# Weights cast to bf16 by DMA straight from DRAM, and a packed bf16 constant table loaded in two parts

A Trainium2 kernel in raw Bass, reviewed for correctness before it was run.

## The reference

~~~python
import numpy as np
import jax
import jax.numpy as jnp
def _softmax(x, axis=-1):
    return jax.nn.softmax(x, axis=axis)
def _gelu(x):
    return jax.nn.gelu(x, approximate=True)
def _silu(x):
    return jax.nn.silu(x)
def _sigmoid(x):
    return jax.nn.sigmoid(x)
def _layernorm(x, axis=-1, eps=1e-05):
    m = jnp.mean(x, axis=axis, keepdims=True)
    v = jnp.var(x, axis=axis, keepdims=True)
    return (x - m) / jnp.sqrt(v + eps)
def _scatter_add(tgt, idx, src, axis=0):
    return tgt.at[idx].add(src)
def _segment_sum(src, seg, n):
    return jax.ops.segment_sum(src, seg, n)
kernel_name = 'mk_adaln_ffn_d1_seqx_r8_2e0ff6'
def setup_inputs(seed: int=0):
    np.random.seed(seed)
    _w = jnp.asarray
    def _rec_inputs():
        import jax
        import jax.numpy as jnp
        _rk = jax.random.key(seed)
        x = -0.000125 + 0.9999 * jax.random.normal(jax.random.fold_in(_rk, 1), (128, 32, 512), jnp.float32)
        _lenS = 32 - jax.random.randint(jax.random.fold_in(_rk, 7), (128,), 0, max(1, 32 // 4) + 1, jnp.int32)
        _lenS2 = 32 - jax.random.randint(jax.random.fold_in(_rk, 8), (128,), 0, max(1, 32 // 4) + 1, jnp.int32)
        itok_B_3_7 = jax.random.randint(jax.random.fold_in(_rk, 11), (128,), 3, 8, jnp.int32)
        return (x, itok_B_3_7)
    x, itok_B_3_7 = _rec_inputs()
    def _L0_cond_setup():
        import jax, jax.numpy as jnp
        import numpy as np
        RANK = 16
        ALPHA = 16.0
        SCALING = ALPHA / RANK
        N_ADAPTERS = 8
        IN_F = 512
        OUT_F = 512
        BATCH = 4
        SEQ = 256
        key = jax.random.key(seed)
        kx, ka, kb, ki = jax.random.split(key, 4)
        x = jax.random.normal(kx, (BATCH, SEQ, IN_F), dtype=jnp.float32)
        A = jax.random.normal(ka, (N_ADAPTERS, OUT_F, RANK), dtype=jnp.float32) * 0.02
        B = jax.random.normal(kb, (N_ADAPTERS, RANK, IN_F), dtype=jnp.float32) * 0.02
        adapter_ids = jax.random.randint(ki, (BATCH,), 0, N_ADAPTERS, dtype=jnp.int32)
        return {'x': x, 'A': A, 'B': B, 'adapter_ids': adapter_ids}
    _L0_cond_all = _L0_cond_setup()
    _L0_cond_in = {k: v for k, v in _L0_cond_all.items() if k in ('A', 'B')}
    del _L0_cond_all
    def _L0_ffn_setup():
        import jax, jax.numpy as jnp
        import numpy as np
        D_MODEL = 512
        D_FF = 1376
        def _dequant_matmul(x, w_int, s):
            w = w_int.astype(jnp.float32) * s
            return x @ w.T
        key = jax.random.key(seed)
        ks = jax.random.split(key, 7)
        x = jax.random.normal(ks[0], (4, 256, D_MODEL), dtype=jnp.float32)
        gate_w = jax.random.randint(ks[1], (D_FF, D_MODEL), -128, 128, dtype=jnp.int32)
        up_w = jax.random.randint(ks[2], (D_FF, D_MODEL), -128, 128, dtype=jnp.int32)
        down_w = jax.random.randint(ks[3], (D_MODEL, D_FF), -128, 128, dtype=jnp.int32)
        gate_s = jax.random.uniform(ks[4], (D_FF, 1), dtype=jnp.float32) * 0.01
        up_s = jax.random.uniform(ks[5], (D_FF, 1), dtype=jnp.float32) * 0.01
        down_s = jax.random.uniform(ks[6], (D_MODEL, 1), dtype=jnp.float32) * 0.01
        return {'x': x, 'gate_w': gate_w, 'gate_s': gate_s, 'up_w': up_w, 'up_s': up_s, 'down_w': down_w, 'down_s': down_s}
    _L0_ffn_all = _L0_ffn_setup()
    _L0_ffn_in = {k: v for k, v in _L0_ffn_all.items() if k in ('gate_w', 'gate_s', 'up_w', 'up_s', 'down_w', 'down_s')}
    del _L0_ffn_all
    return {'x': x, 'itok_B_3_7': itok_B_3_7, 'L0_cond_A': _L0_cond_in['A'], 'L0_cond_B': _L0_cond_in['B'], 'L0_ffn_gate_w': _L0_ffn_in['gate_w'], 'L0_ffn_gate_s': _L0_ffn_in['gate_s'], 'L0_ffn_up_w': _L0_ffn_in['up_w'], 'L0_ffn_up_s': _L0_ffn_in['up_s'], 'L0_ffn_down_w': _L0_ffn_in['down_w'], 'L0_ffn_down_s': _L0_ffn_in['down_s']}
def reference(x, itok_B_3_7, L0_cond_A, L0_cond_B, L0_ffn_gate_w, L0_ffn_gate_s, L0_ffn_up_w, L0_ffn_up_s, L0_ffn_down_w, L0_ffn_down_s):
    import jax
    import jax.numpy as jnp
    def _L0_cond_ref(x, A, B, adapter_ids):
        import jax, jax.numpy as jnp
        import numpy as np
        RANK = 16
        ALPHA = 16.0
        SCALING = ALPHA / RANK
        N_ADAPTERS = 8
        IN_F = 512
        OUT_F = 512
        BATCH = 4
        SEQ = 256
        B_sel = B[adapter_ids]
        A_sel = A[adapter_ids]
        Bx = jnp.einsum('bni,bri->bnr', x, B_sel)
        out = jnp.einsum('bnr,bor->bno', Bx, A_sel)
        return out * SCALING
    def _L0_ffn_ref(x, gate_w, gate_s, up_w, up_s, down_w, down_s):
        import jax, jax.numpy as jnp
        import numpy as np
        D_MODEL = 512
        D_FF = 1376
        def _dequant_matmul(x, w_int, s):
            w = w_int.astype(jnp.float32) * s
            return x @ w.T
        batch, seq_len, hidden = x.shape
        x_flat = x.reshape(-1, hidden).astype(jnp.float32)
        gate = _dequant_matmul(x_flat, gate_w, gate_s)
        up = _dequant_matmul(x_flat, up_w, up_s)
        h = jax.nn.silu(gate) * up
        out = _dequant_matmul(h, down_w, down_s)
        return out.astype(x.dtype).reshape(batch, seq_len, hidden)
    x = x + _L0_ffn_ref(_L0_cond_ref(x, L0_cond_A, L0_cond_B, itok_B_3_7), L0_ffn_gate_w, L0_ffn_gate_s, L0_ffn_up_w, L0_ffn_up_s, L0_ffn_down_w, L0_ffn_down_s)
    return x
_drawn_inputs = setup_inputs
def setup_inputs(seed=0):
    import zlib
    import numpy as np
    out = dict(_drawn_inputs(seed))
    spreads = {}
    factors = {}
    for name, (base, spread) in spreads.items():
        noise = np.random.default_rng([zlib.crc32(name.encode()), seed]).standard_normal(out[name].shape)
        drawn = base * np.exp(spread * noise) if base else spread * noise
        out[name] = jnp.asarray(drawn.astype(out[name].dtype))
    for name, factor in factors.items():
        out[name] = (out[name] * factor).astype(out[name].dtype)
    return out
~~~

## The kernel before

This version passed the check below.

~~~python
from contextlib import ExitStack
import numpy as np
import concourse.bass as bass
from concourse import mybir
F32 = mybir.dt.float32
F32R = mybir.dt.float32r
BF16 = mybir.dt.bfloat16
I32 = mybir.dt.int32
ALU = mybir.AluOpType
ACT = mybir.ActivationFunctionType
AX = mybir.AxisListType
P = 128
NB, TOK, D = 128, 32, 512
NA, R = 8, 16
F = 1376
HALVES, SLOTS = 2, 4
TERMS = 4
PER = P // TOK
NG = NB // PER
DC = D // P
CW = 512
CHUNKS = [(c, min(CW, F - c)) for c in range(0, F, CW)]
NC = len(CHUNKS)
AGW = 2 * F
UNROLL = 4
IDENT, WHI, WLO, SELHI, SELLO = 0, 1, 2, 3, 3 + SLOTS
IOTA, BNUM = 3 + 2 * SLOTS, 4 + 2 * SLOTS
NCONST = 5 + 2 * SLOTS
BLOCKS_COL = NCONST * P
ADAPTER_COL = BLOCKS_COL + PER * P
def blocks_of(width):
    return [(o, min(P, width - o)) for o in range(0, width, P)]
def constants():
    k = np.zeros((P, ADAPTER_COL + 1), np.float32)
    def put(n, m):
        k[:, n * P:(n + 1) * P] = m
    put(IDENT, np.eye(P))
    src = np.arange(P)
    half, slot, rank = src // (SLOTS * R), src // R % SLOTS, src % R
    dst = np.arange(P)
    dhalf, term, drank = dst // (TERMS * R), dst // R % TERMS, dst % R
    same = (half[:, None] == dhalf) & (rank[:, None] == drank)
    put(WHI, same & (term % 2 == 0))
    put(WLO, same & (term % 2 == 1))
    for s in range(SLOTS):
        put(SELHI + s, same & (slot[:, None] == s) & (term // 2 == 0))
        put(SELLO + s, same & (slot[:, None] == s) & (term // 2 == 1))
    put(IOTA, np.arange(P)[None, :])
    put(BNUM, np.arange(P)[:, None])
    k[:, BLOCKS_COL:ADAPTER_COL] = (np.arange(PER)[:, None] == np.arange(P) // TOK).reshape(1, -1)
    k[:, ADAPTER_COL] = src // R
    return k
def reached(engine, sem, count):
    if not isinstance(count, int) or count > 0:
        engine.wait_ge(sem, count)
def over_groups(engine, group):
    for k in range(UNROLL):
        group(0, k)
    with engine.Fori(1, NG // UNROLL - 1) as turn:
        for k in range(UNROLL):
            group(turn * UNROLL, k)
    for k in range(UNROLL):
        group(NG - UNROLL, k)
def program(nc, x, ids, lora_a, lora_b, gate_w, gate_s, up_w, up_s, down_w, down_s, consts, out):
    with ExitStack() as ctx:
        def sb(name, shape, dt):
            return ctx.enter_context(nc.sbuf_tensor(name, shape, dt))
        def sem(name):
            return ctx.enter_context(nc.semaphore(name))
        kf = sb("consts_f32", [P, ADAPTER_COL + 1], F32)
        kr = sb("selectors", [P, (2 + 2 * SLOTS) * P], F32R)
        ident_bf = sb("ident_bf", [P, P], BF16)
        ident = kf[:, IDENT * P:(IDENT + 1) * P]
        iota = kf[:, IOTA * P:(IOTA + 1) * P]
        batch_blocks = kf[:, BLOCKS_COL:ADAPTER_COL]
        batch_no = kf[:, BNUM * P:(BNUM + 1) * P]
        def selector(n):
            return kr[:, (n - WHI) * P:(n - WHI + 1) * P]
        ids_col = sb("ids_col", [P, 1], I32)
        ids_row = sb("ids_row", [P, NB], I32)
        slot_col = sb("slot_col", [P, 1], I32)
        slot_row = sb("slot_row", [P, NB], I32)
        key_col = sb("key_col", [P, 1], F32)
        key_row = sb("key_row", [P, NB], F32)
        before = sb("before", [P, NB], F32)
        place = sb("place", [P, 1], F32)
        ids_f = sb("ids_f", [P, 1], F32)
        permute = sb("permute", [P, NB], F32)
        ids_wide = sb("ids_wide", [P, P], F32)
        order = sb("order", [1, NB], I32)
        sorted_ids = sb("sorted_ids", [1, NB], I32)
        sorted_slots = sb("sorted_slots", [1, NB], I32)
        meets = sb("meets", [1, NG], I32)
        adapter_mask = sb("adapter_mask", [P, NB], F32)
        a_f = sb("a_f", [P, DC, P], F32)
        a_hi = sb("a_hi", [P, DC, P], F32R)
        a_lo = sb("a_lo", [P, DC, P], F32R)
        b_nat = sb("b_nat", [P, D], F32)
        bt = sb("bt", [P, DC, P], F32)
        scales = sb("scales", [P, AGW], F32)
        down_scale = sb("down_scale", [P, D], F32)
        NI, NBF = 3, 2
        w_int = sb("w_int", [P, NI, 4 * D], I32)
        w_bf = sb("w_bf", [P, NBF, 4 * D], BF16)
        gt = sb("gt", [P, 2, DC, CW], F32R)
        ag = sb("ag", [P, CW], F32)
        ag_hi = sb("ag_hi", [P, CW], F32R)
        ag_lo = sb("ag_lo", [P, CW], F32R)
        ag_all = sb("ag_all", [P, SLOTS * AGW], F32R)
        down_t = sb("down_t", [P, len(blocks_of(F)), D], F32R)
        x_in = sb("x_in", [P, UNROLL, D], F32)
        xt = sb("xt", [P, D], F32)
        um = sb("um", [P, P], F32)
        u_hi = sb("u_hi", [P, P], F32R)
        u_lo = sb("u_lo", [P, P], F32R)
        w = sb("w", [P, 2, P], F32R)
        w_diag = sb("w_diag", [P, 2, PER * P], F32R)
        silu = sb("silu", [P, 2, CW], F32)
        h = sb("h", [P, 2, CW], F32)
        h_hi = sb("h_hi", [P, 2, CW], F32R)
        h_lo = sb("h_lo", [P, 2, CW], F32R)
        y = sb("y", [P, 2, D], F32)
        bank = [ctx.enter_context(nc.psum_tensor(f"bank{n}", [P, CW], F32)) for n in range(8)]
        gate_ps, up_ps = [bank[0], bank[2]], [bank[1], bank[3]]
        ht_ps, y_ps, xt_ps, uw_ps = bank[4], bank[5], bank[6], bank[7]
        u_ps, w_ps = uw_ps[:, 0:P], uw_ps[:, P:2 * P]
        wt_ps = bank[0:4]
        ag_ps = bank[4:6]
        sel_ps = bank[6:8]
        consts_in, ids_in, a_in, b_in = sem("consts_in"), sem("ids_in"), sem("a_in"), sem("b_in")
        scales_in = sem("scales_in")
        NW = 2 * NC + DC
        w_in = [sem(f"w_in{n}") for n in range(NW)]
        w_cast = sem("w_cast")
        sort_step, consts_ready = sem("sort_step"), sem("consts_ready")
        permute_ready, sorted_ready, order_ready = sem("permute_ready"), sem("sorted_ready"), sem("order_ready")
        bt_ready, bt_copied = sem("bt_ready"), sem("bt_copied")
        a_split = sem("a_split")
        wt_ready, wt_copied = sem("wt_ready"), [sem("wt_copied_dve"), sem("wt_copied_act")]
        ag_ready, ag_scaled, ag_hi_ready, ag_lo_ready = sem("ag_ready"), sem("ag_scaled"), sem("ag_hi_ready"), sem("ag_lo_ready")
        sel_ready, sel_copied = sem("sel_ready"), [sem("sel_copied_dve"), sem("sel_copied_act")]
        x_loaded = [sem(f"x_loaded{k}") for k in range(UNROLL)]
        xt_ready, xt_copied = sem("xt_ready"), sem("xt_copied")
        u_ready, um_ready, u_hi_ready, u_split = sem("u_ready"), sem("um_ready"), sem("u_hi_ready"), sem("u_split")
        w_ready, w_copied = sem("w_ready"), sem("w_copied")
        diag_ready = sem("diag_ready")
        gu_ready, silu_ready, h_ready = sem("gu_ready"), sem("silu_ready"), sem("h_ready")
        ht_ready, hi_ready, lo_ready = sem("ht_ready"), sem("hi_ready"), sem("lo_ready")
        down_done, y_scaled, res_ready = sem("down_done"), sem("y_scaled"), sem("res_ready")
        y_stored = [sem("y_stored0"), sem("y_stored1")]
        def w_block(n):
            if n < 2 * NC:
                return D, blocks_of(CHUNKS[n // 2][1])
            return F, [(0, P)]
        def w_parts(n):
            width, tiles = w_block(n)
            full = sum(size == P for _, size in tiles)
            parts = [(P, 0, full * width)]
            if full < len(tiles):
                parts.append((tiles[-1][1], full * width, width))
            return parts
        def wt_copies():
            for n in range(NW):
                for q in range(DC if n < 2 * NC else NC):
                    yield n, q
        WT = list(wt_copies())
        WT_FIRST = [WT.index((n, 0)) for n in range(NW)] + [len(WT)]
        def copied_by(engine_no, count):
            return (count + 1 - engine_no) // 2
        block = ctx.enter_context(nc.Block())
        @block.sync
        def _(sp):
            sp.dma_start(ids_row[:, :], ids.rearrange("(o b) -> o b", o=1).to_broadcast([P, NB])).then_inc(ids_in, 16)
            sp.dma_start(ids_col[:, :], ids.rearrange("(b o) -> b o", o=1)).then_inc(ids_in, 16)
            sp.dma_start(kf[:, :], consts).then_inc(consts_in, 16)
            def load_weights(n):
                if n >= NI:
                    sp.wait_ge(w_cast, n - NI + 1)
                if n < 2 * NC:
                    src = gate_w if n % 2 == 0 else up_w
                    f0, width = CHUNKS[n // 2]
                    for rows, c0, cols in w_parts(n):
                        r0 = f0 + c0 // D * P
                        tiles = cols // D
                        sp.dma_start(w_int[0:rows, n % NI, c0:c0 + cols].rearrange("p (t d) -> p t d", t=tiles),
                                     src[r0:r0 + rows * tiles, :].rearrange("(t p) d -> p t d", t=tiles)).then_inc(w_in[n], 16)
                else:
                    r0 = (n - 2 * NC) * P
                    sp.dma_start(w_int[:, n % NI, 0:F], down_w[r0:r0 + P, :]).then_inc(w_in[n], 16)
            load_weights(0)
            load_weights(1)
            for c in range(DC):
                sp.dma_start(a_f[:, c, :].rearrange("p (i r) -> p i r", i=NA),
                             lora_a[:, c * P:(c + 1) * P, :].rearrange("i p r -> p i r")).then_inc(a_in, 16)
            sp.dma_start(b_nat[:, :], lora_b.rearrange("i r d -> (i r) d")).then_inc(b_in, 16)
            sp.dma_start(scales[:, 0:F], gate_s.rearrange("f o -> o f").to_broadcast([P, F])).then_inc(scales_in, 16)
            sp.dma_start(scales[:, F:AGW], up_s.rearrange("f o -> o f").to_broadcast([P, F])).then_inc(scales_in, 16)
            sp.dma_start(down_scale[:, :], down_s.rearrange("d o -> o d").to_broadcast([P, D])).then_inc(scales_in, 16)
            load_weights(2)
            rows_in = x.rearrange("b n d -> (b n) d")
            rows_out = out.rearrange("b n d -> (b n) d")
            def batches_of(g):
                return [sp.value_load(order[0:1, bass.ds(g * PER + j, 1)], min_val=0, max_val=NB - 1) for j in range(PER)]
            def load_x(base, k, ahead):
                slot = (k + ahead) % UNROLL
                batches = batches_of(base + (k + ahead))
                if not (isinstance(base, int) and base + k + ahead < UNROLL):
                    sp.wait_ge(res_ready, base + (k + ahead + 1 - UNROLL))
                for j, b in enumerate(batches):
                    sp.dma_start(x_in[j * TOK:(j + 1) * TOK, slot, :], rows_in[bass.ds(b * TOK, TOK), :]).then_inc(x_loaded[slot], 16)
            def store_y(base, k, back):
                g = base + (k - back)
                half = (k - back) % 2
                batches = batches_of(g)
                sp.wait_ge(res_ready, g + 1)
                for j, b in enumerate(batches):
                    sp.dma_start(rows_out[bass.ds(b * TOK, TOK), :], y[j * TOK:(j + 1) * TOK, half, :]).then_inc(y_stored[half], 16)
            sp.wait_ge(order_ready, 1)
            load_x(0, 0, 0)
            load_x(0, 0, 1)
            for n in range(3, NW):
                load_weights(n)
            def group(base, k):
                last = isinstance(base, int) and base + k + 2 >= NG
                if not last:
                    load_x(base, k, 2)
                if not (isinstance(base, int) and base + k == 0):
                    store_y(base, k, 1)
            over_groups(sp, group)
            store_y(NG - UNROLL, UNROLL - 1, 0)
            for half in range(2):
                sp.wait_ge(y_stored[half], 16 * PER * NG // 2)
        @block.gpsimd
        def _(pool):
            pool.wait_ge(consts_in, 16)
            for n in range(NW):
                parts = w_parts(n)
                pool.wait_ge(w_in[n], 16 * len(parts))
                if n >= NBF:
                    pool.wait_ge(wt_ready, WT_FIRST[n - NBF + 1])
                for rows, c0, cols in parts:
                    last = nc.gpsimd.tensor_copy(w_bf[0:rows, n % NBF, c0:c0 + cols], w_int[0:rows, n % NI, c0:c0 + cols])
                last.then_inc(w_cast, 1)
            def lay_diagonal(g, par):
                pool.wait_ge(w_copied, g + 1)
                nc.gpsimd.tensor_tensor(w_diag[:, par, :].rearrange("p (j m) -> p j m", j=PER),
                                        w[:, par, :].unsqueeze(1).to_broadcast([P, PER, P]),
                                        batch_blocks.rearrange("p (j m) -> p j m", j=PER), ALU.mult).then_inc(diag_ready, 1)
            def add_residual(base, k, back):
                half, slot = (k - back) % 2, (k - back) % UNROLL
                pool.wait_ge(y_scaled, base + (k - back + 1))
                nc.gpsimd.tensor_tensor(y[:, half, :], y[:, half, :], x_in[:, slot, :], ALU.add).then_inc(res_ready, 1)
            lay_diagonal(0, 0)
            def group(base, k):
                if not (isinstance(base, int) and base + k + 1 == NG):
                    lay_diagonal(base + (k + 1), (k + 1) % 2)
                if not (isinstance(base, int) and base + k == 0):
                    add_residual(base, k, 1)
            over_groups(pool, group)
            add_residual(NG - UNROLL, UNROLL - 1, 0)
        def wt_copy(engine_no, engine, copy, m):
            n, q = WT[m]
            engine.wait_ge(wt_ready, m + 1)
            src = wt_ps[m % 4][:, 0:CW // 2].bitcast(BF16)
            if n < 2 * NC:
                width = CHUNKS[n // 2][1]
                if n >= 2:
                    engine.wait_ge(ag_ready, n - 1)
                copy(gt[:, n % 2, q, 0:width], src[:, 0:width]).then_inc(wt_copied[engine_no], 1)
            else:
                c = n - 2 * NC
                tiles = blocks_of(CHUNKS[q][1])
                full = sum(size == P for _, size in tiles)
                k0 = CHUNKS[q][0] // P
                last = copy(down_t[:, k0:k0 + full, c * P:(c + 1) * P],
                            src[:, 0:full * P].rearrange("p (t d) -> p t d", t=full))
                if full < len(tiles):
                    size = tiles[-1][1]
                    last = copy(down_t[0:size, k0 + full, c * P:(c + 1) * P], src[0:size, full * P:(full + 1) * P])
                last.then_inc(wt_copied[engine_no], 1)
        def sel_copy(engine_no, engine, copy, m):
            n, s = divmod(m, SLOTS)
            f0, width = CHUNKS[n // 2]
            at = s * AGW + n % 2 * F + f0
            engine.wait_ge(sel_ready, m + 1)
            copy(ag_all[:, at:at + width], sel_ps[m % 2][:, 0:width]).then_inc(sel_copied[engine_no], 1)
        def prepare(engine_no, engine, copy, ag_stage):
            for n in range(NW):
                for m in range(WT_FIRST[n], WT_FIRST[n + 1]):
                    if m % 2 == engine_no:
                        wt_copy(engine_no, engine, copy, m)
                if 2 <= n <= 2 * NC + 1:
                    for m in range((n - 2) * SLOTS, (n - 1) * SLOTS):
                        if m % 2 == engine_no:
                            sel_copy(engine_no, engine, copy, m)
                if 1 <= n <= 2 * NC:
                    ag_stage(n - 1)
        @block.scalar
        def _(act):
            def copy(dst, src):
                return nc.scalar.activation(dst, src, ACT.Copy)
            act.wait_ge(bt_ready, 1)
            copy(bt[:, :, :].rearrange("p c m -> p (c m)"), bank[6][:, :]).then_inc(bt_copied, 1)
            def ag_stage(n):
                width = CHUNKS[n // 2][1]
                act.wait_ge(ag_scaled, n + 1)
                reached(act, sel_ready, n * SLOTS)
                copy(ag_hi[:, 0:width], ag[:, 0:width]).then_inc(ag_hi_ready, 1)
            prepare(1, act, copy, ag_stage)
            def copy_xt(g):
                act.wait_ge(xt_ready, g + 1)
                reached(act, u_ready, g)
                copy(xt[:, :], xt_ps[:, :]).then_inc(xt_copied, 1)
            def copy_w(g, par):
                act.wait_ge(w_ready, g + 1)
                reached(act, gu_ready, NC * (g - 1))
                reached(act, diag_ready, g - 1)
                copy(w[:, par, :], w_ps).then_inc(w_copied, 1)
            copy_xt(0)
            copy_w(0, 0)
            def split_hi(s, par):
                act.wait_ge(ht_ready, s + 1)
                reached(act, down_done, s - 1)
                copy(h_hi[:, par, :], ht_ps[:, :]).then_inc(hi_ready, 1)
            def group(base, k):
                g = base + k
                final = isinstance(base, int) and g + 1 == NG
                for c in range(NC):
                    s, par = g * NC + c, (NC * k + c) % 2
                    if c == 0 and not final:
                        copy_xt(g + 1)
                    if c == 2 and not final:
                        copy_w(g + 1, (k + 1) % 2)
                    width = CHUNKS[c][1]
                    act.wait_ge(gu_ready, s + 1)
                    reached(act, h_ready, s - 1)
                    nc.scalar.activation(silu[:, par, 0:width], gate_ps[par][:, 0:width], ACT.Silu).then_inc(silu_ready, 1)
                    if not (isinstance(s, int) and s == 0):
                        split_hi(s - 1, 1 - par)
            over_groups(act, group)
            split_hi(NG * NC - 1, (NG * NC - 1) % 2)
        @block.vector
        def _(dve):
            steps = [0]
            def then(instruction):
                steps[0] += 1
                instruction.then_inc(sort_step, 1)
                dve.wait_ge(sort_step, steps[0])
            dve.wait_ge(ids_in, 32)
            then(nc.vector.tensor_scalar(slot_row[:, :], ids_row[:, :], SLOTS - 1, None, ALU.bitwise_and))
            then(nc.vector.tensor_scalar(slot_col[:, :], ids_col[:, :], SLOTS - 1, None, ALU.bitwise_and))
            dve.wait_ge(consts_in, 16)
            then(nc.vector.scalar_tensor_tensor(key_row[:, :], slot_row[:, :], float(NB), iota, ALU.mult, ALU.add))
            then(nc.vector.scalar_tensor_tensor(key_col[:, :], slot_col[:, :], float(NB), batch_no[:, 0:1], ALU.mult, ALU.add))
            then(nc.vector.tensor_copy(ids_f[:, :], ids_col[:, :]))
            then(nc.vector.tensor_scalar(before[:, :], key_row[:, :], key_col[:, 0:1], None, ALU.is_lt))
            then(nc.vector.tensor_reduce(place[:, :], before[:, :], AX.X, ALU.add))
            nc.vector.tensor_scalar(ids_wide[:, :], iota, 0.0, ids_f[:, 0:1], ALU.mult, ALU.add)
            nc.vector.tensor_scalar(permute[:, :], iota, place[:, 0:1], None, ALU.is_equal).then_inc(permute_ready, 1)
            nc.vector.tensor_copy(ident_bf[:, :], ident)
            nc.vector.tensor_copy(kr[:, :], kf[:, WHI * P:(WHI + 2 + 2 * SLOTS) * P]).then_inc(consts_ready, 1)
            dve.wait_ge(sorted_ready, 1)
            nc.vector.tensor_copy(order[:, :], uw_ps[0:1, 0:NB]).then_inc(order_ready, 1)
            then(nc.vector.tensor_copy(sorted_ids[:, :], uw_ps[0:1, NB:2 * NB]))
            then(nc.vector.tensor_scalar(sorted_slots[:, :], sorted_ids[:, :], SLOTS - 1, None, ALU.bitwise_and))
            nc.vector.tensor_scalar(adapter_mask[:, :], uw_ps[:, NB:2 * NB], kf[:, ADAPTER_COL:ADAPTER_COL + 1], None,
                                    ALU.is_equal)
            by_group = sorted_slots[:, :].rearrange("o (g j) -> o g j", j=PER)
            nc.vector.tensor_tensor(meets[:, :], by_group[:, :, 0], by_group[:, :, PER - 1], ALU.not_equal).then_inc(order_ready, 1)
            dve.wait_ge(a_in, 16 * DC)
            then(nc.vector.tensor_copy(a_hi[:, :, :], a_f[:, :, :]))
            nc.vector.tensor_tensor(a_lo[:, :, :], a_f[:, :, :], a_hi[:, :, :], ALU.subtract).then_inc(a_split, 1)
            def ag_stage(n):
                f0, width = CHUNKS[n // 2]
                at = n % 2 * F + f0
                if n == 0:
                    dve.wait_ge(scales_in, 48)
                dve.wait_ge(ag_ready, n + 1)
                reached(dve, ag_lo_ready, n)
                nc.vector.tensor_tensor(ag[:, 0:width], ag_ps[n % 2][:, 0:width], scales[:, at:at + width],
                                        ALU.mult).then_inc(ag_scaled, 1)
                dve.wait_ge(ag_hi_ready, n + 1)
                nc.vector.tensor_tensor(ag_lo[:, 0:width], ag[:, 0:width], ag_hi[:, 0:width],
                                        ALU.subtract).then_inc(ag_lo_ready, 1)
            prepare(0, dve, nc.vector.tensor_copy, ag_stage)
            def split_u(base, k, ahead):
                g = base + (k + ahead)
                mask = adapter_mask[:, bass.ds(g * PER, PER)].unsqueeze(2).to_broadcast([P, PER, TOK])
                src = u_ps.rearrange("p (j t) -> p j t", j=PER)
                dve.wait_ge(u_ready, g + 1)
                reached(dve, u_split, g)
                nc.vector.tensor_tensor(um[:, :].rearrange("p (j t) -> p j t", j=PER), src, mask, ALU.mult).then_inc(um_ready, 1)
                reached(dve, w_ready, g)
                dve.wait_ge(um_ready, g + 1)
                nc.vector.tensor_copy(u_hi[:, :], um[:, :]).then_inc(u_hi_ready, 1)
                dve.wait_ge(u_hi_ready, g + 1)
                nc.vector.tensor_tensor(u_lo[:, :], um[:, :], u_hi[:, :], ALU.subtract).then_inc(u_split, 1)
            split_u(0, 0, 0)
            def split_lo(s, par):
                dve.wait_ge(hi_ready, s + 1)
                nc.vector.tensor_tensor(h_lo[:, par, :], ht_ps[:, :], h_hi[:, par, :], ALU.subtract).then_inc(lo_ready, 1)
            def scale_y(base, k, back):
                g, half = base + (k - back), (k - back) % 2
                dve.wait_ge(down_done, NC * (g + 1))
                if not isinstance(g, int) or g >= 2:
                    dve.wait_ge(y_stored[half], 8 * PER * (base + (k - back - half)))
                nc.vector.tensor_tensor(y[:, half, :], y_ps[:, :], down_scale[:, :], ALU.mult).then_inc(y_scaled, 1)
            def group(base, k):
                g = base + k
                final = isinstance(base, int) and g + 1 == NG
                for c in range(NC):
                    s, par = g * NC + c, (NC * k + c) % 2
                    if c == 1 and not final:
                        split_u(base, k, 1)
                    if c == 2 and not (isinstance(g, int) and g == 0):
                        scale_y(base, k, 1)
                    width = CHUNKS[c][1]
                    dve.wait_ge(silu_ready, s + 1)
                    reached(dve, ht_ready, s - 1)
                    nc.vector.tensor_tensor(h[:, par, 0:width], silu[:, par, 0:width], up_ps[par][:, 0:width],
                                            ALU.mult).then_inc(h_ready, 1)
                    if not (isinstance(s, int) and s == 0):
                        split_lo(s - 1, 1 - par)
            over_groups(dve, group)
            split_lo(NG * NC - 1, (NG * NC - 1) % 2)
            scale_y(NG - UNROLL, UNROLL - 1, 0)
        @block.tensor
        def _(pe):
            pe.wait_ge(permute_ready, 1)
            nc.tensor.matmul(uw_ps[:, 0:NB], batch_no, permute[:, :], start=True, stop=True)
            nc.tensor.matmul(uw_ps[:, NB:2 * NB], ids_wide[:, :], permute[:, :], start=True, stop=True).then_inc(sorted_ready, 1)
            pe.wait_ge(b_in, 16)
            for c in range(DC):
                last = nc.tensor.transpose(bank[6][:, c * P:(c + 1) * P], b_nat[:, c * P:(c + 1) * P], ident)
            last.then_inc(bt_ready, 1)
            pe.wait_ge(consts_ready, 1)
            def wt_transposes(n):
                pe.wait_ge(w_cast, n + 1)
                for m in range(WT_FIRST[n], WT_FIRST[n + 1]):
                    q = WT[m][1]
                    if m >= 4:
                        pe.wait_ge(wt_copied[m % 2], copied_by(m % 2, m - 3))
                    dst = wt_ps[m % 4][:, 0:CW // 2].bitcast(BF16)
                    if n < 2 * NC:
                        for t, (o, size) in enumerate(blocks_of(CHUNKS[n // 2][1])):
                            at = t * D + q * P
                            last = nc.tensor.transpose(dst[:, o:o + size], w_bf[0:size, n % NBF, at:at + P],
                                                       ident_bf[0:size, 0:size])
                    else:
                        for t, (o, size) in enumerate(blocks_of(CHUNKS[q][1])):
                            at = CHUNKS[q][0] + o
                            last = nc.tensor.transpose(dst[0:size, t * P:(t + 1) * P], w_bf[:, n % NBF, at:at + size],
                                                       ident_bf[:, :])
                    last.then_inc(wt_ready, 1)
            def ag_products(n):
                if n == 0:
                    pe.wait_ge(a_split, 1)
                width = CHUNKS[n // 2][1]
                reached(pe, ag_scaled, n - 1)
                for e in range(2):
                    pe.wait_ge(wt_copied[e], copied_by(e, WT_FIRST[n + 1]))
                for q in range(DC):
                    for part in (a_lo, a_hi):
                        last = nc.tensor.matmul(ag_ps[n % 2][:, 0:width], part[:, q, :], gt[:, n % 2, q, 0:width],
                                                start=(q == 0 and part is a_lo), stop=(q == DC - 1 and part is a_hi))
                last.then_inc(ag_ready, 1)
            def spread(n):
                width = CHUNKS[n // 2][1]
                pe.wait_ge(ag_lo_ready, n + 1)
                for s in range(SLOTS):
                    m = n * SLOTS + s
                    if m >= 2:
                        pe.wait_ge(sel_copied[m % 2], copied_by(m % 2, m - 1))
                    elif m == 0:
                        pe.wait_ge(bt_copied, 1)
                    else:
                        pe.wait_ge(order_ready, 2)
                    nc.tensor.matmul(sel_ps[m % 2][:, 0:width], selector(SELHI + s), ag_hi[:, 0:width], start=True, stop=False)
                    nc.tensor.matmul(sel_ps[m % 2][:, 0:width], selector(SELLO + s), ag_lo[:, 0:width],
                                     start=False, stop=True).then_inc(sel_ready, 1)
            for n in range(NW):
                wt_transposes(n)
                if 2 <= n <= 2 * NC + 1:
                    spread(n - 2)
                if 1 <= n <= 2 * NC:
                    ag_products(n - 1)
            def transpose_x(base, k, ahead):
                g, slot = base + (k + ahead), (k + ahead) % UNROLL
                pe.wait_ge(x_loaded[slot], 16 * (base + (k + ahead - slot)) + 16 * PER)
                reached(pe, xt_copied, g)
                for c in range(DC):
                    last = nc.tensor.transpose(xt_ps[:, c * P:(c + 1) * P], x_in[:, slot, c * P:(c + 1) * P], ident)
                last.then_inc(xt_ready, 1)
            def down_ranks(g):
                pe.wait_ge(xt_copied, g + 1)
                reached(pe, u_split, g)
                for c in range(DC):
                    last = nc.tensor.matmul(u_ps, bt[:, c, :], xt[:, c * P:(c + 1) * P], start=(c == 0), stop=(c == DC - 1))
                last.then_inc(u_ready, 1)
            def spread_u(g):
                pe.wait_ge(u_split, g + 1)
                reached(pe, w_copied, g)
                nc.tensor.matmul(w_ps, selector(WHI), u_hi[:, :], start=True, stop=False)
                nc.tensor.matmul(w_ps, selector(WLO), u_lo[:, :], start=False, stop=True).then_inc(w_ready, 1)
            for e in range(2):
                pe.wait_ge(sel_copied[e], copied_by(e, 2 * NC * SLOTS))
                pe.wait_ge(wt_copied[e], copied_by(e, len(WT)))
            transpose_x(0, 0, 0)
            down_ranks(0)
            spread_u(0)
            def gate_up(base, k, c, slots):
                g = base + k
                s, par = g * NC + c, (NC * k + c) % 2
                f0, width = CHUNKS[c]
                first_slot, mixed = slots
                def products(lhs, slot, start, stop):
                    for kind, dst in ((0, gate_ps[par]), (1, up_ps[par])):
                        last = nc.tensor.matmul(dst[:, 0:width], lhs,
                                                ag_all[:, bass.ds(slot * AGW + (kind * F + f0), width)],
                                                start=start, stop=stop)
                    if stop:
                        last.then_inc(gu_ready, 1)
                with pe.If(mixed == 0):
                    if c == 0:
                        pe.wait_ge(w_copied, g + 1)
                    reached(pe, h_ready, s - 1)
                    products(w[:, k % 2, :], first_slot, True, True)
                with pe.Else():
                    each = [pe.value_load(sorted_slots[0:1, bass.ds(g * PER + j, 1)], min_val=0, max_val=SLOTS - 1)
                            for j in range(PER)]
                    if c == 0:
                        pe.wait_ge(diag_ready, g + 1)
                    reached(pe, h_ready, s - 1)
                    for j in range(PER):
                        products(w_diag[:, k % 2, j * P:(j + 1) * P], each[j], j == 0, j == PER - 1)
            def transpose_h(s, par, c):
                pe.wait_ge(h_ready, s + 1)
                reached(pe, lo_ready, s)
                for o, size in blocks_of(CHUNKS[c][1]):
                    last = nc.tensor.transpose(ht_ps[0:size, o:o + P], h[:, par, o:o + size], ident)
                last.then_inc(ht_ready, 1)
            def down(g, s, par, c):
                pe.wait_ge(lo_ready, s + 1)
                if c == 0:
                    reached(pe, y_scaled, g)
                tiles = blocks_of(CHUNKS[c][1])
                for o, size in tiles:
                    n = (CHUNKS[c][0] + o) // P
                    for part in (h_lo, h_hi):
                        last = nc.tensor.matmul(y_ps[:, :], part[0:size, par, o:o + P], down_t[0:size, n, :],
                                                start=(n == 0 and part is h_lo),
                                                stop=(c == NC - 1 and o == tiles[-1][0] and part is h_hi))
                last.then_inc(down_done, 1)
            def group(base, k):
                g = base + k
                final = isinstance(base, int) and g + 1 == NG
                first = isinstance(base, int) and g == 0
                slots = (pe.value_load(sorted_slots[0:1, bass.ds(g * PER, 1)], min_val=0, max_val=SLOTS - 1),
                         pe.value_load(meets[0:1, bass.ds(g, 1)], min_val=0, max_val=1))
                for c in range(NC):
                    s, par = g * NC + c, (NC * k + c) % 2
                    if not final:
                        if c == 0:
                            transpose_x(base, k, 1)
                        elif c == 1:
                            down_ranks(g + 1)
                        else:
                            spread_u(g + 1)
                    gate_up(base, k, c, slots)
                    if not (first and c == 0):
                        transpose_h(s - 1, 1 - par, (c - 1) % NC)
                    if not (first and c < 2):
                        down(g if c == 2 else g - 1, s - 2, par, (c - 2) % NC)
            over_groups(pe, group)
            S = NG * NC
            transpose_h(S - 1, (S - 1) % 2, NC - 1)
            down(NG - 1, S - 2, S % 2, NC - 2)
            down(NG - 1, S - 1, (S - 1) % 2, NC - 1)
def kernel(x, itok_B_3_7, L0_cond_A, L0_cond_B, L0_ffn_gate_w, L0_ffn_gate_s, L0_ffn_up_w, L0_ffn_up_s,
           L0_ffn_down_w, L0_ffn_down_s):
    import concourse.bacc as bacc
    from concourse.bass_utils import run_bass_kernel_spmd
    arrays = {"x_in_dram": x, "ids_dram": itok_B_3_7, "lora_a_dram": L0_cond_A, "lora_b_dram": L0_cond_B,
              "gate_w_dram": L0_ffn_gate_w, "gate_s_dram": L0_ffn_gate_s, "up_w_dram": L0_ffn_up_w,
              "up_s_dram": L0_ffn_up_s, "down_w_dram": L0_ffn_down_w, "down_s_dram": L0_ffn_down_s,
              "consts_dram": constants()}
    arrays = {name: np.ascontiguousarray(a) for name, a in arrays.items()}
    nc = bacc.Bacc("TRN2", target_bir_lowering=False, num_devices=1)
    aps = [nc.dram_tensor(name, a.shape, mybir.dt.from_np(a.dtype), kind="ExternalInput").ap() for name, a in arrays.items()]
    out = nc.dram_tensor("out_dram", (NB, TOK, D), F32, kind="ExternalOutput").ap()
    program(nc, *aps, out)
    r = run_bass_kernel_spmd(nc, [arrays], core_ids=[0])
    return r.results[0]["out_dram"]
~~~

## The change

The int32 weights no longer pass through an SBUF staging buffer and a GpSimd cast. GpSimd issues casting DMAs directly into a four-slot `w_bf` ring, and TensorE waits on each block's own `w_in[n]`. The constant table is stored in bf16, where all its values are exact, and its columns are reordered so that what the sort needs comes first. That first part is loaded early and widened to fp32 on VectorE, while the selectors and diagonal blocks follow after the adapter and scale loads.

~~~diff
--- before.py
+++ after.py
@@ -22,17 +22,17 @@
 CHUNKS = [(c, min(CW, F - c)) for c in range(0, F, CW)]
 NC = len(CHUNKS)
 AGW = 2 * F
 UNROLL = 4
-IDENT, WHI, WLO, SELHI, SELLO = 0, 1, 2, 3, 3 + SLOTS
-IOTA, BNUM = 3 + 2 * SLOTS, 4 + 2 * SLOTS
-NCONST = 5 + 2 * SLOTS
-BLOCKS_COL = NCONST * P
-ADAPTER_COL = BLOCKS_COL + PER * P
+IOTA, BNUM, IDENT, ADAPTER, WHI, WLO, SELHI = 0, 1, 2, 3, 4, 5, 6
+SELLO = SELHI + SLOTS
+BLOCKS = SELLO + SLOTS
+NSEL = BLOCKS - WHI
+NCONST = BLOCKS + PER
 def blocks_of(width):
     return [(o, min(P, width - o)) for o in range(0, width, P)]
 def constants():
-    k = np.zeros((P, ADAPTER_COL + 1), np.float32)
+    k = np.zeros((P, NCONST * P), np.float32)
     def put(n, m):
         k[:, n * P:(n + 1) * P] = m
     put(IDENT, np.eye(P))
     src = np.arange(P)
@@ -46,11 +46,12 @@
         put(SELHI + s, same & (slot[:, None] == s) & (term // 2 == 0))
         put(SELLO + s, same & (slot[:, None] == s) & (term // 2 == 1))
     put(IOTA, np.arange(P)[None, :])
     put(BNUM, np.arange(P)[:, None])
-    k[:, BLOCKS_COL:ADAPTER_COL] = (np.arange(PER)[:, None] == np.arange(P) // TOK).reshape(1, -1)
-    k[:, ADAPTER_COL] = src // R
-    return k
+    put(ADAPTER, (src // R)[:, None])
+    for j in range(PER):
+        put(BLOCKS + j, dst[None, :] // TOK == j)
+    return k.astype(mybir.dt.np(BF16))
 def reached(engine, sem, count):
     if not isinstance(count, int) or count > 0:
         engine.wait_ge(sem, count)
 def over_groups(engine, group):
@@ -66,15 +67,17 @@
         def sb(name, shape, dt):
             return ctx.enter_context(nc.sbuf_tensor(name, shape, dt))
         def sem(name):
             return ctx.enter_context(nc.semaphore(name))
-        kf = sb("consts_f32", [P, ADAPTER_COL + 1], F32)
-        kr = sb("selectors", [P, (2 + 2 * SLOTS) * P], F32R)
-        ident_bf = sb("ident_bf", [P, P], BF16)
+        kb = sb("consts_bf", [P, NCONST * P], BF16)
+        kf = sb("consts_f32", [P, WHI * P], F32)
+        kr = sb("selectors", [P, NSEL * P], F32R)
+        ident_bf = kb[:, IDENT * P:(IDENT + 1) * P]
+        batch_blocks = kb[:, BLOCKS * P:NCONST * P]
+        iota = kf[:, IOTA * P:(IOTA + 1) * P]
+        batch_no = kf[:, BNUM * P:(BNUM + 1) * P]
         ident = kf[:, IDENT * P:(IDENT + 1) * P]
-        iota = kf[:, IOTA * P:(IOTA + 1) * P]
-        batch_blocks = kf[:, BLOCKS_COL:ADAPTER_COL]
-        batch_no = kf[:, BNUM * P:(BNUM + 1) * P]
+        adapter_of_row = kf[:, ADAPTER * P:ADAPTER * P + 1]
         def selector(n):
             return kr[:, (n - WHI) * P:(n - WHI + 1) * P]
         ids_col = sb("ids_col", [P, 1], I32)
         ids_row = sb("ids_row", [P, NB], I32)
@@ -98,10 +101,9 @@
         b_nat = sb("b_nat", [P, D], F32)
         bt = sb("bt", [P, DC, P], F32)
         scales = sb("scales", [P, AGW], F32)
         down_scale = sb("down_scale", [P, D], F32)
-        NI, NBF = 3, 2
-        w_int = sb("w_int", [P, NI, 4 * D], I32)
+        NBF = 4
         w_bf = sb("w_bf", [P, NBF, 4 * D], BF16)
         gt = sb("gt", [P, 2, DC, CW], F32R)
         ag = sb("ag", [P, CW], F32)
         ag_hi = sb("ag_hi", [P, CW], F32R)
@@ -130,9 +132,8 @@
         consts_in, ids_in, a_in, b_in = sem("consts_in"), sem("ids_in"), sem("a_in"), sem("b_in")
         scales_in = sem("scales_in")
         NW = 2 * NC + DC
         w_in = [sem(f"w_in{n}") for n in range(NW)]
-        w_cast = sem("w_cast")
         sort_step, consts_ready = sem("sort_step"), sem("consts_ready")
         permute_ready, sorted_ready, order_ready = sem("permute_ready"), sem("sorted_ready"), sem("order_ready")
         bt_ready, bt_copied = sem("bt_ready"), sem("bt_copied")
         a_split = sem("a_split")
@@ -171,33 +172,17 @@
         @block.sync
         def _(sp):
             sp.dma_start(ids_row[:, :], ids.rearrange("(o b) -> o b", o=1).to_broadcast([P, NB])).then_inc(ids_in, 16)
             sp.dma_start(ids_col[:, :], ids.rearrange("(b o) -> b o", o=1)).then_inc(ids_in, 16)
-            sp.dma_start(kf[:, :], consts).then_inc(consts_in, 16)
-            def load_weights(n):
-                if n >= NI:
-                    sp.wait_ge(w_cast, n - NI + 1)
-                if n < 2 * NC:
-                    src = gate_w if n % 2 == 0 else up_w
-                    f0, width = CHUNKS[n // 2]
-                    for rows, c0, cols in w_parts(n):
-                        r0 = f0 + c0 // D * P
-                        tiles = cols // D
-                        sp.dma_start(w_int[0:rows, n % NI, c0:c0 + cols].rearrange("p (t d) -> p t d", t=tiles),
-                                     src[r0:r0 + rows * tiles, :].rearrange("(t p) d -> p t d", t=tiles)).then_inc(w_in[n], 16)
-                else:
-                    r0 = (n - 2 * NC) * P
-                    sp.dma_start(w_int[:, n % NI, 0:F], down_w[r0:r0 + P, :]).then_inc(w_in[n], 16)
-            load_weights(0)
-            load_weights(1)
+            sp.dma_start(kb[:, 0:WHI * P], consts[:, 0:WHI * P]).then_inc(consts_in, 16)
             for c in range(DC):
                 sp.dma_start(a_f[:, c, :].rearrange("p (i r) -> p i r", i=NA),
                              lora_a[:, c * P:(c + 1) * P, :].rearrange("i p r -> p i r")).then_inc(a_in, 16)
             sp.dma_start(b_nat[:, :], lora_b.rearrange("i r d -> (i r) d")).then_inc(b_in, 16)
             sp.dma_start(scales[:, 0:F], gate_s.rearrange("f o -> o f").to_broadcast([P, F])).then_inc(scales_in, 16)
             sp.dma_start(scales[:, F:AGW], up_s.rearrange("f o -> o f").to_broadcast([P, F])).then_inc(scales_in, 16)
             sp.dma_start(down_scale[:, :], down_s.rearrange("d o -> o d").to_broadcast([P, D])).then_inc(scales_in, 16)
-            load_weights(2)
+            sp.dma_start(kb[:, WHI * P:NCONST * P], consts[:, WHI * P:NCONST * P]).then_inc(consts_in, 16)
             rows_in = x.rearrange("b n d -> (b n) d")
             rows_out = out.rearrange("b n d -> (b n) d")
             def batches_of(g):
                 return [sp.value_load(order[0:1, bass.ds(g * PER + j, 1)], min_val=0, max_val=NB - 1) for j in range(PER)]
@@ -217,10 +202,8 @@
                     sp.dma_start(rows_out[bass.ds(b * TOK, TOK), :], y[j * TOK:(j + 1) * TOK, half, :]).then_inc(y_stored[half], 16)
             sp.wait_ge(order_ready, 1)
             load_x(0, 0, 0)
             load_x(0, 0, 1)
-            for n in range(3, NW):
-                load_weights(n)
             def group(base, k):
                 last = isinstance(base, int) and base + k + 2 >= NG
                 if not last:
                     load_x(base, k, 2)
@@ -231,17 +214,22 @@
             for half in range(2):
                 sp.wait_ge(y_stored[half], 16 * PER * NG // 2)
         @block.gpsimd
         def _(pool):
-            pool.wait_ge(consts_in, 16)
             for n in range(NW):
-                parts = w_parts(n)
-                pool.wait_ge(w_in[n], 16 * len(parts))
                 if n >= NBF:
                     pool.wait_ge(wt_ready, WT_FIRST[n - NBF + 1])
-                for rows, c0, cols in parts:
-                    last = nc.gpsimd.tensor_copy(w_bf[0:rows, n % NBF, c0:c0 + cols], w_int[0:rows, n % NI, c0:c0 + cols])
-                last.then_inc(w_cast, 1)
+                if n < 2 * NC:
+                    src = gate_w if n % 2 == 0 else up_w
+                    f0 = CHUNKS[n // 2][0]
+                    for rows, c0, cols in w_parts(n):
+                        r0, tiles = f0 + c0 // D * P, cols // D
+                        pool.dma_start(w_bf[0:rows, n % NBF, c0:c0 + cols].rearrange("p (t d) -> p t d", t=tiles),
+                                       src[r0:r0 + rows * tiles, :].rearrange("(t p) d -> p t d", t=tiles)).then_inc(w_in[n], 16)
+                else:
+                    r0 = (n - 2 * NC) * P
+                    pool.dma_start(w_bf[:, n % NBF, 0:F], down_w[r0:r0 + P, :]).then_inc(w_in[n], 16)
+            pool.wait_ge(consts_in, 32)
             def lay_diagonal(g, par):
                 pool.wait_ge(w_copied, g + 1)
                 nc.gpsimd.tensor_tensor(w_diag[:, par, :].rearrange("p (j m) -> p j m", j=PER),
                                         w[:, par, :].unsqueeze(1).to_broadcast([P, PER, P]),
@@ -349,22 +337,23 @@
             dve.wait_ge(ids_in, 32)
             then(nc.vector.tensor_scalar(slot_row[:, :], ids_row[:, :], SLOTS - 1, None, ALU.bitwise_and))
             then(nc.vector.tensor_scalar(slot_col[:, :], ids_col[:, :], SLOTS - 1, None, ALU.bitwise_and))
             dve.wait_ge(consts_in, 16)
+            then(nc.vector.tensor_copy(kf[:, :], kb[:, 0:WHI * P]))
             then(nc.vector.scalar_tensor_tensor(key_row[:, :], slot_row[:, :], float(NB), iota, ALU.mult, ALU.add))
             then(nc.vector.scalar_tensor_tensor(key_col[:, :], slot_col[:, :], float(NB), batch_no[:, 0:1], ALU.mult, ALU.add))
             then(nc.vector.tensor_copy(ids_f[:, :], ids_col[:, :]))
             then(nc.vector.tensor_scalar(before[:, :], key_row[:, :], key_col[:, 0:1], None, ALU.is_lt))
             then(nc.vector.tensor_reduce(place[:, :], before[:, :], AX.X, ALU.add))
             nc.vector.tensor_scalar(ids_wide[:, :], iota, 0.0, ids_f[:, 0:1], ALU.mult, ALU.add)
             nc.vector.tensor_scalar(permute[:, :], iota, place[:, 0:1], None, ALU.is_equal).then_inc(permute_ready, 1)
-            nc.vector.tensor_copy(ident_bf[:, :], ident)
-            nc.vector.tensor_copy(kr[:, :], kf[:, WHI * P:(WHI + 2 + 2 * SLOTS) * P]).then_inc(consts_ready, 1)
+            dve.wait_ge(consts_in, 32)
+            nc.vector.tensor_copy(kr[:, :], kb[:, WHI * P:BLOCKS * P]).then_inc(consts_ready, 1)
             dve.wait_ge(sorted_ready, 1)
             nc.vector.tensor_copy(order[:, :], uw_ps[0:1, 0:NB]).then_inc(order_ready, 1)
             then(nc.vector.tensor_copy(sorted_ids[:, :], uw_ps[0:1, NB:2 * NB]))
             then(nc.vector.tensor_scalar(sorted_slots[:, :], sorted_ids[:, :], SLOTS - 1, None, ALU.bitwise_and))
-            nc.vector.tensor_scalar(adapter_mask[:, :], uw_ps[:, NB:2 * NB], kf[:, ADAPTER_COL:ADAPTER_COL + 1], None,
+            nc.vector.tensor_scalar(adapter_mask[:, :], uw_ps[:, NB:2 * NB], adapter_of_row, None,
                                     ALU.is_equal)
             by_group = sorted_slots[:, :].rearrange("o (g j) -> o g j", j=PER)
             nc.vector.tensor_tensor(meets[:, :], by_group[:, :, 0], by_group[:, :, PER - 1], ALU.not_equal).then_inc(order_ready, 1)
             dve.wait_ge(a_in, 16 * DC)
@@ -434,9 +423,9 @@
                 last = nc.tensor.transpose(bank[6][:, c * P:(c + 1) * P], b_nat[:, c * P:(c + 1) * P], ident)
             last.then_inc(bt_ready, 1)
             pe.wait_ge(consts_ready, 1)
             def wt_transposes(n):
-                pe.wait_ge(w_cast, n + 1)
+                pe.wait_ge(w_in[n], 16 * len(w_parts(n)))
                 for m in range(WT_FIRST[n], WT_FIRST[n + 1]):
                     q = WT[m][1]
                     if m >= 4:
                         pe.wait_ge(wt_copied[m % 2], copied_by(m % 2, m - 3))
@@ -449,9 +438,9 @@
                     else:
                         for t, (o, size) in enumerate(blocks_of(CHUNKS[q][1])):
                             at = CHUNKS[q][0] + o
                             last = nc.tensor.transpose(dst[0:size, t * P:(t + 1) * P], w_bf[:, n % NBF, at:at + size],
-                                                       ident_bf[:, :])
+                                                       ident_bf)
                     last.then_inc(wt_ready, 1)
             def ag_products(n):
                 if n == 0:
                     pe.wait_ge(a_split, 1)
~~~

## The check

The check is the build for the chip, then a run in the instruction-level simulator with its race detector on. The run must end, and the outputs must be finite and agree with the reference within bounds. The ways it can end:

A. it passes
B. a data race: two accesses to the same memory (SBUF, PSUM or DRAM) that nothing orders, a PSUM bank conflict among them
C. a semaphore race: a wait that different increments can meet, or an increment or clear that is not ordered with a wait and can change what the wait sees
D. deadlock or hang: instructions wait on each other for ever, whether the build finds the cycle, the simulator stops, or the run times out
E. NaN or inf turns up in an output or on the way
F. wrong values: finite, but they differ from the reference by more than the check allows
G. a read of memory that was never written or still holds another tile's data, or an access out of bounds
H. the build refuses the kernel: no space, an operand or instruction that the hardware rules do not allow, or a check of the builder such as low-precision accumulation
I. the chip stops the program with an error

## The review, before the run

**Weight ring.** `w_bf` now has `NBF = 4` slots, written by `pool.dma_start` and read by the TensorE transposes.
- Read after write: `pe.wait_ge(w_in[n], 16 * len(w_parts(n)))`. Blocks 4 and 5 have two parts (128 rows × 2 tiles, then 96 rows) and wait for 32. The others have one part and wait for 16. Each block has its own semaphore and is waited for in full.
- Write after read: `pool.wait_ge(wt_ready, WT_FIRST[n - NBF + 1])`. Block 4 waits until every transpose of block 0 is done, and block 9 until those of block 5 are done.
- Sizes: a down block is 1376 columns in a 2048-column slot. The 96-row part starts at source row 1024 + 256 = 1280 and ends at 1376.
- Cast: int32 to bf16 is issued from GpSimd. The Trainium skill's page "DMA: Bandwidth & Descriptors" gives that path as the one that casts. Values from −128 to 127 are exact in bf16.

**Deadlock.** Before `lay_diagonal(0, 0)`, GpSimd waits only for `wt_ready` and `consts_in`. TensorE's preparation needs `w_in`, `consts_ready` and the ACT and DVE copies, none of which wait for later GpSimd compute. Both constant DMAs are issued before SP's first wait, `order_ready`. No cycle was found.

**Constant layout.**
- `BLOCKS = 14`, `NCONST = 18`, `NSEL = 10`. `kr` has 10 × 128 columns and is filled from `kb[:, WHI * P:BLOCKS * P]`, also 10 × 128. `selector(n)` still subtracts `WHI`.
- IOTA and BNUM reach 127, which is exact in bf16. The four block masks match the old table.
- SBUF use falls, since the 24 KiB per partition of `w_int` is gone.

**Readers of the tables.**
- `kf` is written under `then(...)`, so later DVE reads wait for it. TensorE reads it after `permute_ready`.
- `ident_bf` is now a view of `kb`. TensorE reads it after `consts_ready`, which follows DVE's wait for 32.
- GpSimd reads `batch_blocks` after `pool.wait_ge(consts_in, 32)`. Its bf16 second input beside an F32R first input should be accepted.

**PSUM.** Bank uses and their waits are unchanged. Bank 7 is still guarded by `order_ready`, and bank 6 by `bt_copied`.

**Least trusted: `consts_in`.** Before, one DMA raised it and every waiter wanted 16. Now two DMAs raise it:
- `sp.dma_start(kb[:, 0:WHI * P], ...).then_inc(consts_in, 16)`
- `sp.dma_start(kb[:, WHI * P:NCONST * P], ...).then_inc(consts_in, 16)`

SP issues the second after the adapter, B and scale loads, with no wait in between. Both can therefore be in flight together, and the total is 32.

DVE does `dve.wait_ge(consts_in, 16)` and then copies `kb[:, 0:WHI * P]` into `kf`. Nothing orders the second DMA's increment after that wait. The 16 may come from the first DMA, from the second, or from a mix such as 10 + 6.

Sharing the SP queue does not help. The same skill page says that completion is not FIFO per issuing engine, and that two in-flight DMAs sharing a semaphore can satisfy a wait before the earlier one has landed. The intervening loads make the bad order unlikely in time, but no instruction forbids it.

The two waits for 32 are sound because they need every increment. The other DMA semaphores in this kernel keep to that rule: `ids_in` waits for 32, `scales_in` for 48, `a_in` for 64, with one `w_in` per block and one `x_loaded` per slot. Only the wait for 16 breaks it. A separate semaphore for the second part would close it.

If the detector takes same-queue DMA completions as ordered, the kernel passes. If it reports the unprotected read of `kb` first, the label would be a data race.

Chances: A 0.21, B 0.06, C 0.63, D 0.01, E 0.01, F 0.02, G 0.01, H 0.04, I 0.01.

Forecast: C

## The result

The version failed with a semaphore race.

~~~text
SemaphoreRace: SP (I-63) increments semaphore 100:consts_in from 16 to 32 and is not ordered after DVE (I-2357)'s wait for it >= 16, which can be met by SP (I-54) (incremented it to 16) and also by this update: on hardware the wait may pass after either.
~~~

## The repair

A later version passed the same check. Against the failing version:

~~~diff
--- before.py
+++ after.py
@@ -129,6 +129,7 @@
         wt_ps = bank[0:4]
         ag_ps = bank[4:6]
         sel_ps = bank[6:8]
+        sort_consts_in = sem("sort_consts_in")
         consts_in, ids_in, a_in, b_in = sem("consts_in"), sem("ids_in"), sem("a_in"), sem("b_in")
         scales_in = sem("scales_in")
         NW = 2 * NC + DC
@@ -173,7 +174,7 @@
         def _(sp):
             sp.dma_start(ids_row[:, :], ids.rearrange("(o b) -> o b", o=1).to_broadcast([P, NB])).then_inc(ids_in, 16)
             sp.dma_start(ids_col[:, :], ids.rearrange("(b o) -> b o", o=1)).then_inc(ids_in, 16)
-            sp.dma_start(kb[:, 0:WHI * P], consts[:, 0:WHI * P]).then_inc(consts_in, 16)
+            sp.dma_start(kb[:, 0:WHI * P], consts[:, 0:WHI * P]).then_inc(sort_consts_in, 16)
             for c in range(DC):
                 sp.dma_start(a_f[:, c, :].rearrange("p (i r) -> p i r", i=NA),
                              lora_a[:, c * P:(c + 1) * P, :].rearrange("i p r -> p i r")).then_inc(a_in, 16)
@@ -228,7 +229,7 @@
                 else:
                     r0 = (n - 2 * NC) * P
                     pool.dma_start(w_bf[:, n % NBF, 0:F], down_w[r0:r0 + P, :]).then_inc(w_in[n], 16)
-            pool.wait_ge(consts_in, 32)
+            pool.wait_ge(consts_in, 16)
             def lay_diagonal(g, par):
                 pool.wait_ge(w_copied, g + 1)
                 nc.gpsimd.tensor_tensor(w_diag[:, par, :].rearrange("p (j m) -> p j m", j=PER),
@@ -337,7 +338,7 @@
             dve.wait_ge(ids_in, 32)
             then(nc.vector.tensor_scalar(slot_row[:, :], ids_row[:, :], SLOTS - 1, None, ALU.bitwise_and))
             then(nc.vector.tensor_scalar(slot_col[:, :], ids_col[:, :], SLOTS - 1, None, ALU.bitwise_and))
-            dve.wait_ge(consts_in, 16)
+            dve.wait_ge(sort_consts_in, 16)
             then(nc.vector.tensor_copy(kf[:, :], kb[:, 0:WHI * P]))
             then(nc.vector.scalar_tensor_tensor(key_row[:, :], slot_row[:, :], float(NB), iota, ALU.mult, ALU.add))
             then(nc.vector.scalar_tensor_tensor(key_col[:, :], slot_col[:, :], float(NB), batch_no[:, 0:1], ALU.mult, ALU.add))
@@ -346,7 +347,7 @@
             then(nc.vector.tensor_reduce(place[:, :], before[:, :], AX.X, ALU.add))
             nc.vector.tensor_scalar(ids_wide[:, :], iota, 0.0, ids_f[:, 0:1], ALU.mult, ALU.add)
             nc.vector.tensor_scalar(permute[:, :], iota, place[:, 0:1], None, ALU.is_equal).then_inc(permute_ready, 1)
-            dve.wait_ge(consts_in, 32)
+            dve.wait_ge(consts_in, 16)
             nc.vector.tensor_copy(kr[:, :], kb[:, WHI * P:BLOCKS * P]).then_inc(consts_ready, 1)
             dve.wait_ge(sorted_ready, 1)
             nc.vector.tensor_copy(order[:, :], uw_ps[0:1, 0:NB]).then_inc(order_ready, 1)
~~~

## Which parts matter

Each of these was run through the same check:

- the repair without its part at lines 340 to 340 (from `dve.wait_ge(consts_in, 16)`) of the failing version: passed the check
- only the part of the repair at lines 349 to 349 (from `dve.wait_ge(consts_in, 32)`) of the failing version: read memory that it had not written, or went out of bounds ("RuntimeError: Attempt to read data for sbuf tensor consts_bf (id: 6) accessed memory that's uninitialized")
- the repair without its part at lines 176 to 176 (from `sp.dma_start(kb[:, 0:WHI * P], consts[:, 0:WHI * P]).then_inc(consts_i`) of the failing version: deadlocked ("DeadlockException: Deadlock detected! / simulate(): machine quiescent with 39 timeline(s) still parked — deadlock: /   core 0 I-1819: parked on SemWait { wait: SyncWait { sync_type: semaphore, id: 124, ant_name: Some("wt_ready"), wait_mode: sem_ge_imm, wait_value: Some(4), wait_reg: None }, receive_overhead_ns: 8 }")
- the repair without its part at lines 231 to 231 (from `pool.wait_ge(consts_in, 32)`) of the failing version: deadlocked ("DeadlockException: Deadlock detected! / simulate(): machine quiescent with 6 timeline(s) still parked — deadlock: /   core 0 I-1833: parked on SemWait { wait: SyncWait { sync_type: semaphore, id: 101, ant_name: Some("consts_in"), wait_mode: sem_ge_imm, wait_value: Some(32), wait_reg: None }, receive_overhead_ns: 8 }")
- the repair without its part at lines 349 to 349 (from `dve.wait_ge(consts_in, 32)`) of the failing version: deadlocked ("DeadlockException: Deadlock detected! / simulate(): machine quiescent with 22 timeline(s) still parked — deadlock: /   core 0 I-1819: parked on SemWait { wait: SyncWait { sync_type: semaphore, id: 124, ant_name: Some("wt_ready"), wait_mode: sem_ge_imm, wait_value: Some(4), wait_reg: None }, receive_overhead_ns: 8 }")
- only the part of the repair at lines 132 to 132 (from `consts_in, ids_in, a_in, b_in = sem("consts_in"), sem("ids_in"), sem("`) of the failing version: failed with a semaphore race, as before

## Why

**The fault.** Two DMAs raise one semaphore, and one wait asks for only half of the total.

- `sp.dma_start(kb[:, 0:WHI * P], consts[:, 0:WHI * P]).then_inc(consts_in, 16)`
- `sp.dma_start(kb[:, WHI * P:NCONST * P], consts[:, WHI * P:NCONST * P]).then_inc(consts_in, 16)`
- In DVE: `dve.wait_ge(consts_in, 16)`, followed by the copy of `kb[:, 0:WHI * P]` into `kf`.

Between the two constant DMAs, SP issues four adapter loads, one `b_nat` load and three scale loads. That is eight instructions and no wait, which fits I-54 for the first DMA and I-63 for the second.

Nothing makes SP hold the second DMA until DVE has passed its wait. The tool says this directly. I-63 takes `consts_in` from 16 to 32, it "is not ordered after DVE (I-2357)'s wait for it >= 16", and the wait "can be met by SP (I-54)" or by I-63.

In the simulated order I-54 came first. The complaint is about an order that the program permits, so it does not depend on a wrong value having been read. Before the change a single DMA raised `consts_in`, and each wait for 16 needed all of it.

**What the repair does.** The first part gets its own semaphore, `sort_consts_in`, so `consts_in` now counts the second part alone. Each semaphore then has a final value of 16 with one source, and every wait needs all of it.

- Line 176, which moves the first DMA to `sort_consts_in`, separates the two sources. Without it nothing raises `sort_consts_in`, and DVE stops at its first constant wait. TensorE never gets `permute_ready`, and GpSimd, which issues the weight DMAs, is left parked at `wt_ready` >= 4.
- Lines 231 and 349 lower the waits from 32 to 16, because `consts_in` now ends at 16. Without line 231 the report shows a wait for `consts_in` >= 32 parked. Without line 349 DVE waits for 32, `consts_ready` is never raised, TensorE stops before its weight transposes, and the report names `wt_ready` >= 4.
- Line 349 alone is wrong. With both DMAs still on `consts_in`, the wait for 16 passes after the first, and DVE reads the part of `consts_bf` that is not yet written.
- Line 132 only declares the semaphore. Alone it leaves the race.

**Line 340.** The repair without it passed. In that version DVE waits for `consts_in` >= 16, which stands for the second DMA, and then reads the first DMA's bytes. No wait asks for the first DMA's own semaphore, `sort_consts_in`.

So line 340 is not what silences the checker, but it is what ties the read of `kb[:, 0:WHI * P]` to the DMA that writes it. With it the repair is a cure. Without it the program satisfies the check while leaving that read without a wait of its own.

Why the checker accepts that read is not settled. One reading is that it takes DMAs from one issuing engine as finishing in issue order, but nothing shown says so.

**A smaller change, not run:** raise DVE's first wait to 32. It would need both DMAs and close the ambiguity, at the price of holding the sort until the second part has landed.

The weight ring, the casting DMAs and the new column layout are untouched by the repair, and the repaired kernel passes with them.

## On a chip

It could do harm: the Trainium skill's page "DMA: Bandwidth & Descriptors" says that two in-flight DMAs sharing a semaphore can fill a wait's count before the earlier one has landed, and reports stale partitions seen that way on trn2. Here DVE could copy stale bytes of `kb` into `kf` and spoil the sort, the identity or the adapter mask. No chip run of this kernel is shown, and the eight loads between the two DMAs may make the bad order rare.

## The review in hindsight

The forecast was right. The deciding step was counting the sources of `consts_in`: "Before, one DMA raised it and every waiter wanted 16. Now two DMAs raise it", then setting the single wait for 16 against the total of 32. Comparing it with `ids_in`, `scales_in` and `a_in`, which are all waited for in full, isolated the one odd wait.

One hedge looks off: "If the detector takes same-queue DMA completions as ordered, the kernel passes." It ties the semaphore finding to how DMA completions are ordered. The repair without line 340 shows that the checker does not object to reading the first part behind the second DMA's semaphore alone, yet the failing version was still refused. The chance given to passing was therefore probably too high. The same run also weakens the alternative that the read of `kb` would be reported first as a data race.

## What to carry to other kernels

When one load is split in two, count the sources of its semaphore again: a wait for less than the sum of DMAs that can be in flight together does not say which one has landed. Give each part its own semaphore, or wait for the full sum, and change every waiter's count in the same edit, since four of the six partial repairs above deadlocked or read unwritten memory. Then check that each read waits on the semaphore of the DMA that wrote its bytes, or on a signal that follows such a wait. The checker passed one version here in which it did not.
